# A change to a kernel

A Trainium2 kernel in raw Bass. Each change is traced through the code before it is run; then its result is given, and at the end why.

## The inputs

The reference program's inputs, by name, type and shape:

~~~text
x: float32 [8, 128, 128]
cond_1024: float32 [8, 128]
fside_Bx1x1024x16_0: float32 [8, 1, 128, 16]
L0_cond_router_W: float32 [256, 8]
L0_cond_router_bias: float32 [8]
L0_cond_w1: float32 [128, 256]
L0_cond_w3: float32 [128, 256]
L0_cond_w2: float32 [256, 128]
L0_cond_W1e: float32 [8, 128, 128]
L0_cond_W2e: float32 [8, 128, 128]
L0_ffn_router_w: float32 [8, 128]
L0_ffn_w1: float32 [128, 1536]
L0_ffn_w2: float32 [1536, 128]
L1_cond_W_z: float32 [128, 128]
L1_cond_U_z: float32 [128, 128]
L1_cond_C_z: float32 [128, 128]
L1_cond_b_z: float32 [128]
L1_cond_W_r: float32 [128, 128]
L1_cond_U_r: float32 [128, 128]
L1_cond_C_r: float32 [128, 128]
L1_cond_b_r: float32 [128]
L1_cond_W: float32 [128, 128]
L1_cond_U: float32 [128, 128]
L1_cond_C: float32 [128, 128]
L1_cond_b: float32 [128]
L1_ffn_W1: float32 [8, 128, 512]
L1_ffn_b1: float32 [8, 512]
L1_ffn_W2: float32 [8, 512, 128]
L1_ffn_b2: float32 [8, 128]
L1_ffn_gate_w: float32 [128, 8]
L1_ffn_gate_b: float32 [8]
L1_ffn_temperature: float32 []
L2_cond_W: float32 [128, 128]
L2_cond_fc_bias: float32 [128]
L2_ffn_gate_w: float32 [128, 8]
L2_ffn_gate_b: float32 [8]
L2_ffn_w1: float32 [8, 128, 512]
L2_ffn_b1: float32 [8, 512]
L2_ffn_w2: float32 [8, 512, 128]
L2_ffn_b2: float32 [8, 128]
L3_cond_Wx: float32 [128, 128]
L3_cond_Wh: float32 [128, 128]
L3_cond_b: float32 [128]
L3_ffn_P_w: float32 [64, 128]
L3_ffn_U1: float32 [12, 64]
L3_ffn_U2: float32 [12, 64]
L3_ffn_U3: float32 [12, 64]
L3_ffn_W1: float32 [12, 512, 128]
L3_ffn_W2: float32 [12, 128, 512]
L3_ffn_b2: float32 [12, 128]
~~~

## The kernel

This version passes the check below. Parts that the changes do not touch are left out, as marked.

~~~python
from contextlib import ExitStack
import concourse.bass as bass
from concourse import mybir
F32 = mybir.dt.float32
F32R = mybir.dt.float32r
ALU = mybir.AluOpType
ACT = mybir.ActivationFunctionType
AX = mybir.AxisListType
P = 128
B, T, D = 8, 128, 128
CT = 32
CHUNKS = T // CT
N = CT * B
TILES = N // P
E = 8
E3 = 12
NR3 = 3
F = 512
Q = F // P
R = 16
# ... lines 21 to 35 left out
UNITS = L0_UNITS[:-HOLD] + layer_units("A", 0) + L0_UNITS[-HOLD:]
# ... lines 37 to 40 left out
SLOTS = len(UNITS) + 2
AT = {u: n for n, u in enumerate(UNITS)}
A_START = AT["A", 0, 0]
C3 = AT["A", 0, CHUNKS - 1]
# ... lines 45 to 49 left out
W1_SLOTS = [AT[stream, i, k] for k in (1, 2) for stream, i in zip("AAABBB", (7, 9, 11, 7, 9, 11))]
# ... lines 51 to 54 left out
DOWNS = [n for n, u in enumerate(UNITS) if fills_y(u)]
def gru_steps(n):
    if n >= A_START:
        return [n - A_START + CT] if n - A_START < (CHUNKS - 1) * CT else []
    return []
def beat(n, quarter):
    g = 4 * (n - GRU_SLOT) + quarter
    if not GRU_SLOT <= n < A_START or g // 3 >= CT or g % 3 == 2:
        return None, None
    return (g // 3, None) if g % 3 == 0 else (None, g // 3)
def rnn_steps(n):
# ... lines 66 to 72 stand in the diff
def x_mid(n):
    names = [(name, unit(n - lag)[2]) for name, lag, place in (
        ("c", 4, ("C", 5)), ("f", 4, ("F", 5)), ("logits", 5, ("C", 5)), ("sum0", 3, ("A", LU - 1)),
        ("sum1", 3, ("B", LU - 1)), ("w0", 6, ("A", 0)), ("w1", 6, ("B", 0))) if unit(n - lag)[:2] == place]
    return names
def x_late(n):
    names = [("mid", m) for m in range(3) if n == MID_SLOT + m // 2]
    names += [("zp", unit(n - 3)[2])] if unit(n - 3)[:2] == ("A", LU - 1) else []
    names += [(name, 0) for name, slot in (("addr", L3_ADDR), ("score", L3_SCORE), ("dw", L3_DW)) if slot == n]
    return names
X = []
for n in range(SLOTS):
    X += x_early(n) + x_mid(n) + x_late(n)
X += [("sum1", CHUNKS - 1)]
M_PRO, M_L3 = 2, 4
U_X, Y_L3 = 2, 2 * E3 // 4
def m_of(*name):
    return M_PRO + X.index(name)
# ... lines 91 to 99 left out
class OwnOrder:
    def __init__(self, engine, sem):
        self.engine, self.sem, self.n = engine, sem, 0
    def __call__(self, instruction):
        instruction.then_inc(self.sem, 1)
        self.n += 1
        self.engine.wait_ge(self.sem, self.n)
def adaln_ffn_program(nc, a, out):
    with ExitStack() as ctx:
        def sb(name, shape, dtype=F32, scope=ctx):
            return scope.enter_context(nc.sbuf_tensor(name, shape, dtype))
# ... lines 111 to 114 left out
        def sem(name):
            return ctx.enter_context(nc.semaphore(name))
        ident = sb("ident", [P, P])
# ... lines 118 to 161 left out
        NG = TILES * NR3 * E3
# ... lines 163 to 173 left out
        scaled = [sb("scaled_hi", [P, E3, N], F32R), None]
        hid3 = [sb("hid3_hi", [P, 2, 512], F32R), None]
        scaled[1] = sb("scaled_lo", [P, E3, N], F32R)
# ... lines 177 to 188 left out
        with ExitStack() as early:
# ... lines 190 to 201 left out
            pair_bias = sb("pair_bias", [40, 4 * D], scope=early)
            cond_pair = sb("cond_pair", [40, D], scope=early)
            l0f_rw_in = sb("l0f_rw_in", [E, D], scope=early)
            b1_in = sb("b1_in", [2 * E * Q, P], scope=early)
# ... lines 206 to 218 stand in the diff
        score = sb("score", [P, NG])
        sig_a = sb("sig_a", [P, NG])
        sig_b = sb("sig_b", [P, NG])
        cmp_a = sb("cmp_a", [P, TILES * E * E])
# ... lines 223 to 227 left out
        comb = sb("comb", [P, NG])
# ... lines 229 to 233 left out
        top = sb("top", [P, E])
        den = sb("den", [P, E])
        okay = sb("okay", [P, E])
        R12 = [score, sig_a, sig_b, rank, mask, gap, top, den]
# ... lines 238 to 243 stand in the diff
        ZR = psum("ZR")
        HH = psum("HH")
        ident_made, consts = sem("ident_made"), sem("consts")
        ld_first, ld_l0f = sem("ld_first"), sem("ld_l0f")
        ld_x, ld_small, ld_l0, ld_late = sem("ld_x"), sem("ld_small"), sem("ld_l0"), sem("ld_late")
        ld_w13 = sem("ld_w13")
        ld_l1, ld_l2, ld_w1, ld_w2 = sem("ld_l1"), sem("ld_l2"), sem("ld_w1"), [sem(f"ld_w2_{third}") for third in range(E3 // 4)]
        u_full, u_free = sem("u_full"), sem("u_free")
        y_full, y_free = sem("y_full"), sem("y_free")
        m_full, m_free = sem("m_full"), sem("m_free")
        e_full, ga_full, gd_full = sem("e_full"), sem("ga_full"), sem("gd_full")
        l3_hid = sem("l3_hid")
        set_up = sem("set_up")
        l0_sig, silu_done = sem("l0_sig"), sem("silu_done")
        gru_zr, gru_gates, gru_rh = sem("gru_zr"), sem("gru_gates"), sem("gru_rh")
        gru_hh, gru_cand, gru_h, gru_keep = sem("gru_hh"), sem("gru_cand"), sem("gru_h"), sem("gru_keep")
        l1_split, z_scaled, pre_full, l2_gelu = sem("l1_split"), sem("z_scaled"), sem("pre_full"), sem("l2_gelu")
        up_hi, up_split = sem("up_hi"), (sem("l1_up_split"), sem("l2_up_split"))
        pair_ready, gru_scaled = sem("pair_ready"), sem("gru_scaled")
        w1_turned, w1_hi, w1_split, w2_hi = sem("w1_turned"), sem("w1_hi"), sem("w1_split"), sem("w2_hi")
# ... lines 264 to 270 stand in the diff
        rnn_pre, rnn_h = sem("rnn_pre"), sem("rnn_h")
        l3_consts, l3_ready, out_done = sem("l3_consts"), sem("l3_ready"), sem("out_done")
        dve_own, pool_own = sem("dve_own"), sem("pool_own")
        W13_LOADS, L0_LOADS, L0F_LOADS, L12_LOADS, W1_LOADS, W2_LOADS = 2, 3, 2, 2, 4, 4
        first_loads = [
            (cond[:, :], a["cond_1024"]),
            (rows[:, 0:E], a["L0_cond_router_bias"].unsqueeze(0)),
            (rows[:, E:2 * E], a["L1_ffn_gate_b"].unsqueeze(0)),
            (rows[:, 2 * E:3 * E], a["L2_ffn_gate_b"].unsqueeze(0)),
            (rows[:, 3 * E:], a["L1_ffn_temperature"].unsqueeze(0)),
# ... lines 281 to 306 left out
        late_loads += [
# ... lines 308 to 310 left out
            (gate_w[:, 1, :], a["L2_ffn_gate_w"]),
            (rnn_b[:, :], a["L3_cond_b"].unsqueeze(1)),
            (l3_b2[0:E3, :], a["L3_ffn_b2"]),
            (rnn_w[:, 0, :], a["L3_cond_Wx"]),
# ... lines 315 to 322 stand in the diff
            return M[m_of(*name) % 2]
        block = ctx.enter_context(nc.Block())
        @block.sync
        def _(sp):
            sp.dma_start(x_in, a["x"].rearrange("b t d -> t b d")).then_inc(ld_x, 16)
            sp.dma_start(l0_w13[:, 0, :], a["L0_cond_w1"]).then_inc(ld_w13, 16)
            sp.dma_start(l0_w13[:, 1, :], a["L0_cond_w3"]).then_inc(ld_w13, 16)
            for dst, src in first_loads:
                sp.dma_start(dst, src).then_inc(ld_first, 16)
            sp.dma_start(l0_up[:, :, :], a["L0_cond_W1e"].rearrange("e c h -> c e h")).then_inc(ld_l0, 16)
            sp.dma_start(l0_w2[:, :, :], a["L0_cond_w2"].rearrange("(q p) d -> p q d", p=P)).then_inc(ld_l0, 16)
            sp.dma_start(l0_dn[:, :, :], a["L0_cond_W2e"].rearrange("e h c -> h e c")).then_inc(ld_l0, 16)
            sp.dma_start(l0f_up[:, :], a["L0_ffn_w1"]).then_inc(ld_l0f, 16)
            sp.dma_start(l0f_dn[:, :, :], a["L0_ffn_w2"].rearrange("(q p) d -> p q d", p=P)).then_inc(ld_l0f, 16)
            for dst, src in address_loads:
                sp.dma_start(dst, src).then_inc(ld_small, 16)
            sp.dma_start(l1_up_raw[:, :, :], a["L1_ffn_W1"].rearrange("e d f -> d e f")).then_inc(ld_l1, 16)
            sp.wait_ge(zeros, 4)
            for dst, src in late_loads:
                sp.dma_start(dst, src).then_inc(ld_late, 16)
            sp.dma_start(l1_dn[:, :, :, :], a["L1_ffn_W2"].rearrange("e (q p) d -> p e q d", p=P)).then_inc(ld_l1, 16)
            sp.dma_start(l2_up_raw[:, :, :], a["L2_ffn_w1"].rearrange("e d f -> d e f")).then_inc(ld_l2, 16)
            sp.dma_start(l2_dn[:, :, :, :], a["L2_ffn_w2"].rearrange("e (q p) d -> p e q d", p=P)).then_inc(ld_l2, 16)
            for b in range(W1_LOADS):
                sp.dma_start(stage[at(b * 32, 32), :].rearrange("p (j d) -> p j d", d=32),
                             a["L3_ffn_W1"].rearrange("e (j p) d -> p (e j) d", p=32)[:, :, at(b * 32, 32)]).then_inc(ld_w1, 16)
            sp.wait_ge(u_full, U_X + AT["A", LU - 1, CHUNKS - 1] + 1)
            for third in range(E3 // 4):
                for b in range(W2_LOADS):
# ... lines 352 to 358 stand in the diff
                        sp.dma_start(out[i * (P // CT) + b, c * CT:(c + 1) * CT, :],
                                     acc_a[b * CT:(b + 1) * CT, i, :]).then_inc(out_done, 16)
            sp.wait_ge(out_done, CHUNKS * B * 16)
        @block.gpsimd
        def _(pool):
            own = OwnOrder(pool, pool_own)
            own(pool.memset(ident[:, :], 0.0))
            pool.affine_select(out=ident[:, :], in_=ident[:, :], compare_op=ALU.not_equal, fill=1.0,
                               base=0, pattern=[[-1, P]], channel_multiplier=1).then_inc(ident_made, 1)
# ... lines 368 to 378 left out
            own(pool.affine_select(out=pair, in_=pair, compare_op=ALU.not_equal, fill=1.0,
                                   base=0, pattern=[[0, CT], [-1, B]], channel_multiplier=1))
            own(pool.affine_select(out=pair, in_=pair, compare_op=ALU.not_equal, fill=1.0,
                                   base=-32, pattern=[[0, CT], [-1, B]], channel_multiplier=1))
            rm = rank_mask[:, 0:B]
            own(pool.affine_select(out=rm, in_=rm, compare_op=ALU.is_ge, fill=0.0,
                                   base=0, pattern=[[-R, B]], channel_multiplier=1))
            pool.affine_select(out=rm, in_=rm, compare_op=ALU.is_ge, fill=0.0,
                               base=R - 1, pattern=[[R, B]], channel_multiplier=-1).then_inc(consts, 1)
            for t, n in ((earlier8, E), (earlier12, E3)):
                pool.affine_select(out=t[:, :, :], in_=t[:, :, :], compare_op=ALU.is_gt, fill=0.0,
                                   base=0, pattern=[[1, n], [-1, n]], channel_multiplier=0).then_inc(consts, 1)
            pool.wait_ge(m_free, m_of("mid", 1) + 1)
# ... lines 392 to 394 left out
            nc.gpsimd.tensor_tensor(out=pair_w[32:40, :], in0=pair_bias[32:40, :], in1=pair_w[32:40, :],
                                    op=ALU.subtract).then_inc(pair_ready, 1)
            pool.wait_ge(pair_ready, 1)
            pool.wait_ge(ld_late, 16 * LATE)
            nc.gpsimd.tensor_scalar(gru_u[:, 2, :], gru_u[:, 2, :], 0.5, None, ALU.mult).then_inc(gru_scaled, 1)
            pool.wait_ge(gru_scaled, 1)
            for e in range(E):
# ... lines 402 to 404 left out
                nc.gpsimd.tensor_tensor(out=l1_up_lo[:, e, :], in0=l1_up_raw[:, e, :], in1=l1_up_hi[:, e, :],
                                        op=ALU.subtract).then_inc(up_split[0], 1)
            pool.wait_ge(up_split[0], E)
            def gru_keep_of(step):
                h = h_gru[:, at((step - 1) % (2 * CT) * B, B)]
                if step:
                    pool.wait_ge(gru_h, step)
                pool.wait_ge(gru_gates, 2 * step + 2)
                own(nc.gpsimd.tensor_scalar(zh[:, :], zr_s[:, 0, :], -0.5, 0.5, ALU.mult, ALU.add))
                nc.gpsimd.tensor_tensor(out=keep[:, :], in0=zh[:, :], in1=h, op=ALU.mult).then_inc(gru_keep, 1)
# ... lines 415 to 429 stand in the diff
                                        in1=scaled[0][:, 2 * j:2 * j + 2, :].rearrange("p e n -> p (e n)"),
                                        op=ALU.subtract).then_inc(scaled_all, 1)
            def hidden_low(c, half):
                pool.wait_ge(l3_hid_hi, 2 * c + half + 1)
                nc.gpsimd.tensor_tensor(out=hid3[1][:, half, :], in0=gated[:, half, :], in1=hid3[0][:, half, :],
                                        op=ALU.subtract).then_inc(l3_hid_all, 1)
            for j in POOL_FIRST:
                scaled_low(0, j)
            for c in range(CHUNKS - 1):
# ... lines 439 to 442 left out
            for half in range(2):
                hidden_low(CHUNKS - 1, half)
        @block.scalar
        def _(sc):
            for dst, src in small_loads:
                if dst is small_loads[3][0]:
                    sc.wait_ge(zeros, 1)
                sc.dma_start(dst, src).then_inc(ld_small, 16)
            sc.wait_ge(ident_made, 1)
            nc.scalar.activation(table[:, :], ident[:, 0:1], ACT.Tanh)
            sc.wait_ge(u_full, 2)
            nc.scalar.activation(xT.rearrange("d (t b) -> d b t", b=B)[:, 4:8, :],
                                 U[1][:, :].rearrange("d (b t) -> d b t", b=4), ACT.Copy).then_inc(u_free, 1)
            def sigmoid_c():
                sc.wait_ge(m_free, M_PRO)
                nc.scalar.activation(sig_a[:, 0:T * B // P * E], score[:, 0:T * B // P * E], ACT.Sigmoid).then_inc(l0_sig, 1)
            def mid_copies(n):
                if n == MID_SLOT + 1:
                    m = bank_of("mid", 0)
                    sc.wait_ge(m_full, m_of("mid", 0) + 1)
                    nc.scalar.activation(l2_uT[:, :], m[:, 0:P], ACT.Copy)
                    nc.scalar.activation(l2_wT[:, :], m[:, P:2 * P], ACT.Copy).then_inc(m_free, 1)
                if n == MID_SLOT + 2:
                    m = bank_of("mid", 2)
                    sc.wait_ge(m_full, m_of("mid", 2) + 1)
                    sc.wait_ge(m_free, m_of("mid", 1) + 1)
                    nc.scalar.activation(b1T[:, :], m[:, 0:2 * E * Q], ACT.Copy)
                    nc.scalar.activation(l3_pT[:, :], m[:, 128:128 + DA], ACT.Copy)
                    nc.scalar.activation(l3_uT[:, :], m[0:DA, 256:256 + NR3 * E3], ACT.Copy).then_inc(m_free, 1)
            def gru_gates_of(step):
                sc.wait_ge(gru_zr, 2 * step + 1)
                nc.scalar.activation(zr_s[:, 1, :], HH[:, at(step % CT * B, B)], ACT.Tanh, scale=0.5).then_inc(gru_gates, 1)
                sc.wait_ge(gru_zr, 2 * step + 2)
                nc.scalar.activation(zr_s[:, 0, :], ZR[:, at(step % CT * B, B)], ACT.Tanh, scale=0.5).then_inc(gru_gates, 1)
            def gru_cand_of(step):
                sc.wait_ge(gru_hh, step + 1)
                nc.scalar.activation(cand[:, :], HH[:, at(N + step % CT * B, B)], ACT.Tanh).then_inc(gru_cand, 1)
            def rnn_step(step):
                sc.wait_ge(rnn_pre, step + 1)
                nc.scalar.activation(h3[:, at((step + 1) * B, B)], ZR[:, at(step % CT * B, B)], ACT.Tanh,
                                     bias=rnn_b[:, 0:1]).then_inc(rnn_h, 1)
            def hidden(n):
# ... lines 485 to 487 left out
                sc.wait_ge(u_full, U_X + n + 1)
                if (stream, i) == ("C", 0):
                    nc.scalar.activation(act[:, :], U[n % 2][:, :], ACT.Tanh, scale=0.5).then_inc(e_full, 1)
                elif stream == "C":
                    nc.scalar.activation(gated[:, n % 4, :], U[n % 2][:, :], ACT.Gelu).then_inc(ga_full, 1)
                elif stream == "F":
                    nc.scalar.activation(relu[:, i % 2, :], U[n % 2][:, :], ACT.Relu).then_inc(relu_done, 1)
# ... lines 495 to 500 left out
            def square_l0(n):
                stream, i, k = unit(n)
                if stream == "F":
                    sc.wait_ge(relu_done, k * 6 + i + 1)
                    nc.scalar.activation(gated[:, n % 4, :], relu[:, i % 2, :], ACT.Square).then_inc(ga_full, 1)
            def sigmoid_l0(n):
                if n in SIG_SLOT:
                    sc.wait_ge(m_free, m_of("logits", SIG_SLOT.index(n)) + 1)
                    nc.scalar.activation(sig_a[:, 0:TILES * E], score[:, 0:TILES * E], ACT.Sigmoid).then_inc(l0_sig, 1)
            def table_of(func):
                nc.scalar.activation(table[:, :], ident[:, 0:1], func)
            def softmax_tanh(count, n, r=R12):
                sc.wait_ge(soft_gap, count)
                nc.scalar.activation(r[1][:, 0:n], r[5][:, 0:n], ACT.Tanh, scale=0.5).then_inc(soft_tanh, 1)
            def routing(n):
# ... lines 516 to 518 left out
                if n == L3_SCORE + 2:
                    softmax_tanh(2 * CHUNKS, TILES * NR3 * E3, R3)
            def l2_input(n):
                if unit(n - 4)[:2] == ("A", LU - 1):
                    k = unit(n - 4)[2]
                    sc.wait_ge(pre_full, k + 1)
                    nc.scalar.activation(l2_in[:, :], bank_of("zp", k)[:, 0:N], ACT.Gelu).then_inc(l2_gelu, 1)
            def up_high(n):
                for l in range(2):
                    if n not in UP_HI_SLOTS[l]:
                        continue
                    e = UP_HI_SLOTS[l].index(n)
                    if e == 0:
                        sc.wait_ge((ld_l1, ld_l2)[l], 16 * L12_LOADS)
                        if l == 1:
# ... lines 534 to 540 stand in the diff
                if n - 1 in AHEAD:
                    scaled_first_high(AHEAD.index(n - 1))
                if n in W1_SLOTS:
                    e = W1_SLOTS.index(n)
                    sc.wait_ge(w1_turned, e + 1)
                    nc.scalar.activation(l3_up[0][:, e, :], l3_up_turned[:, e, :], ACT.Copy).then_inc(w1_hi, 1)
                if 0 <= n - W2_SLOT < E3:
                    e = n - W2_SLOT
                    sc.wait_ge(w2_turned, e + 1)
                    nc.scalar.activation(l3_dn[0][:, e, :, :], l3_dn_turned[:, e, :, :], ACT.Copy).then_inc(w2_hi, 1)
            for n in range(A_START):
                for quarter in range(4):
                    gates, cand_step = beat(n, quarter)
                    if gates is not None:
                        gru_gates_of(gates)
                    if cand_step is not None:
# ... lines 557 to 579 left out
            for n in range(A_START, SLOTS):
# ... lines 581 to 588 left out
                l3_high(n - 1)
                for step in rnn[1:]:
                    rnn_step(step)
                sigmoid_l0(n)
# ... lines 593 to 602 stand in the diff
                        step(half * 8 + s)
                    if half == 0 and route_next:
                        softmax_tanh(2 * CHUNKS + c + 2, TILES * NR3 * E3, R3)
                    sc.wait_ge(u_full, U0_L3 + c * 2 + half + 1)
                    sc.wait_ge(y_full, Y0_L3 + c * Y_L3)
# ... lines 608 to 615 stand in the diff
            l3(CHUNKS - 1, idle, False)
        @block.vector
        def _(dve):
            own = OwnOrder(dve, dve_own)
            v = nc.vector
            def tt(out, in0, in1, op):
                return v.tensor_tensor(out=out, in0=in0, in1=in1, op=op)
            def ts(out, in0, s1, op0, s2=None, op1=None):
                if op1 is None:
# ... lines 625 to 628 left out
            def grp(t, g, n):
                return t[:, 0:g * n].rearrange("p (g n) -> p g n", g=g)
            def over(t, g, n):
                return t[:, 0:g].unsqueeze(2).to_broadcast([P, g, n])
# ... lines 633 to 646 left out
            def rank_mask_top(g, n, k, room, r=R12, parts=range(2)):
                score, sig_a, sig_b, rank, mask, gap, top, den = r
# ... lines 649 to 654 left out
            def top_mask(scores, g, n, k, room):
                rank_compare(scores, g, n, room)
                rank_mask_top(g, n, k, room)
            def softmax_gaps(g, n, r=R12):
                score, sig_a, sig_b, rank, mask, gap, top, den = r
                own(v.tensor_reduce(out=top[:, 0:g], in_=grp(score, g, n), axis=AX.X, op=ALU.max))
                tt(grp(gap, g, n), grp(score, g, n), over(top, g, n), ALU.subtract).then_inc(soft_gap, 1)
            def softmax_terms(count, g, n, r=R12):
                m = g * n
                score, sig_a, sig_b, rank, mask, gap, top, den = r
                dve.wait_ge(soft_tanh, count)
                own(ts(sig_b[:, 0:m], sig_a[:, 0:m], -1.0, ALU.mult, 1.0, ALU.add))
                own(v.reciprocal(sig_b[:, 0:m], sig_b[:, 0:m]))
                own(stt(sig_a[:, 0:m], sig_a[:, 0:m], 1.0, sig_b[:, 0:m], ALU.add, ALU.mult))
            def softmax_combine(g, n, comb_to, r=R12):
                m = g * n
                score, sig_a, sig_b, rank, mask, gap, top, den = r
# ... lines 672 to 684 stand in the diff
                h = h_of(step - 1)
                dve.wait_ge(gru_gates, 2 * step + 1)
                if step:
                    dve.wait_ge(gru_h, step)
                stt(rh[:, :], zr_s[:, 1, :], 1.0, h, ALU.add, ALU.mult).then_inc(gru_rh, 1)
            def gru_update(step):
                dve.wait_ge(gru_cand, step + 1)
                dve.wait_ge(gru_keep, step + 1)
                own(stt(fresh[:, :], zr_s[:, 0, :], 1.0, cand[:, :], ALU.add, ALU.mult))
                stt(h_of(step), fresh[:, :], 0.5, keep[:, :], ALU.mult, ALU.add).then_inc(gru_h, 1)
            def split_l1(step):
                if step % CT not in (CT // 2 + 4, CT - 1):
                    return
                half = step % CT == CT - 1
# ... lines 699 to 703 left out
                tt(l1_x[1][:, cols], src, l1_x[0][:, cols], ALU.subtract).then_inc(l1_split, 1)
            dve.wait_ge(u_full, 1)
            v.tensor_copy(xT.rearrange("d (t b) -> d b t", b=B)[:, 0:4, :],
                          U[0][:, :].rearrange("d (b t) -> d b t", b=4)).then_inc(u_free, 1)
            dve.wait_ge(m_full, 1)
            own(v.tensor_copy(condT[:, :], M[0][:, 0:B]))
            v.tensor_copy(cond_tok[:, :].rearrange("d (t b) -> d t b", b=B),
                          condT[:, :].unsqueeze(1).to_broadcast([P, P // B, B])).then_inc(set_up, 1)
            own(v.tensor_copy(bc[:, :], M[0][:, B:B + 3 * E + 1]))
            v.tensor_copy(l0f_rw[:, :], M[0][:, 64:64 + E]).then_inc(m_free, 1)
# ... lines 714 to 718 left out
            def scores_c():
                dve.wait_ge(m_full, M_PRO)
                own(v.tensor_copy(okay[:, :], M[1][:, SX:SX + E]))
                tt(grp(score, GX, E), grp(M[1], GX, E), okay[:, :].unsqueeze(1).to_broadcast([P, GX, E]), ALU.add).then_inc(m_free, 1)
# ... lines 723 to 736 left out
            def add_expert(j, pieces, part, acc, comb, first=False):
                if part == 0:
                    dve.wait_ge(y_full, j + 1)
# ... lines 740 to 762 left out
            def finish(n):
                stream, i, k = unit(n)
                if (stream, i) == ("C", 0):
                    dve.wait_ge(e_full, k + 1)
                    stt(silu[:, :], act[:, :], 1.0, U[n % 2][:, :], ALU.add, ALU.mult).then_inc(silu_done, 1)
# ... lines 768 to 824 left out
            def turn_w2(n):
# ... lines 826 to 831 left out
                if 0 <= e - 2 < E3:
                    dve.wait_ge(w2_hi, e - 1)
                    tt(l3_dn[1][:, e - 2, :, :], l3_dn_turned[:, e - 2, :, :], l3_dn[0][:, e - 2, :, :],
                       ALU.subtract).then_inc(w2_split, 1)
# ... lines 836 to 843 left out
            def add_layer(n):
                stream, i, k = unit(n)
                if stream and stream in "AB" and i % 2 == 1:
                    j, e = DOWNS.index(n), i // 2
                    acc, comb_l = ((acc_a, comb_a), (acc_b, comb_b))[stream == "B"]
                    if e == 0:
                        dve.wait_ge(comb_ready, routed(int(stream == "B"), k))
                    for part in range(TILES):
                        add_expert(j, [(t * D, t, t, e) for t in range(TILES)], part, acc, comb_l, e == 0)
            def routing_scores(l, k):
                bank = taken(f"logits{l}", k)
                tt(grp(score, TILES, E), grp(bank, TILES, E),
                   bc[:, (1 + l) * E:(2 + l) * E].unsqueeze(1).to_broadcast([P, TILES, E]), ALU.add).then_inc(m_free, 1)
                dve.wait_ge(m_free, m_of(f"logits{l}", k) + 1)
# ... lines 858 to 860 left out
            def layer_sums(n):
                stream, i, k = unit(n - 3)
                if (stream, i) == ("A", LU - 1):
                    x = x1[:, at(k * N, N)]
                    tt(x, x, taken("sum0", k)[:, 0:N], ALU.add).then_inc(m_free, 1)
                    tt(z1m[:, :].rearrange("p (t b) -> p t b", b=B), taken("zp", k)[:, N:].rearrange("p (t b) -> p t b", b=B),
                       rank_mask[:, 0:B].unsqueeze(1).to_broadcast([P, CT, B]), ALU.mult).then_inc(z_scaled, 1)
                if (stream, i) == ("B", LU - 1):
                    tt(x3[:, at(k * N, N)], x1[:, at(k * N, N)], taken("sum1", k)[:, 0:N], ALU.add).then_inc(m_free, 1)
                stream, i, k = unit(n - 4)
                if (stream, i) == ("A", LU - 1):
                    dve.wait_ge(l2_gelu, k + 1)
                    own(v.tensor_copy(l2_x[0][:, :], l2_in[:, :]))
                    tt(l2_x[1][:, :], l2_in[:, :], l2_x[0][:, :], ALU.subtract).then_inc(m_free, 1)
            def routing(n):
                for l, stream in enumerate("AB"):
                    for back in (0, 1, 2, 3, 4, 6):
# ... lines 878 to 890 left out
                        if back == 6:
                            v.tensor_copy((combT_a, combT_b)[l][0:E, :], taken(f"w{l}", k)[0:E, 0:N]).then_inc(m_free, 1)
            def l3_gather(c):
                dve.wait_ge(rnn_h, (c + 1) * CT)
# ... lines 895 to 899 left out
            def l3_address(idx, bank):
                dve.wait_ge(m_full, idx + 1)
                v.tensor_copy(addr, bank[0:DA, 0:N]).then_inc(m_free, 1)
            GR = TILES * NR3
            def l3_scores(idx, bank):
                dve.wait_ge(m_full, idx + 1)
                v.tensor_copy(R3[0][:, :], bank[:, 0:GR * E3]).then_inc(m_free, 1)
                dve.wait_ge(m_free, idx + 1)
                softmax_gaps(GR, E3, R3)
            def l3_compare(parts=range(3)):
                rank_compare(R3[0], GR, E3, (l3_cmp_a, l3_cmp_b), parts)
            def l3_mask(parts=range(2)):
# ... lines 912 to 920 stand in the diff
                if n == L3_SCORE:
# ... lines 922 to 941 stand in the diff
                if n == L3_SCORE + 6:
                    softmax_terms(2 * CHUNKS, GR, E3, R3)
# ... lines 944 to 949 stand in the diff
                    if gates is not None:
                        gru_reset(gates)
                    if cand_step is not None:
                        gru_update(cand_step)
# ... lines 954 to 968 left out
            for n in range(A_START, SLOTS):
# ... lines 970 to 990 left out
                    add_layer(n - 3)
                up_low(n)
                turn_w1(n)
                turn_w2(n)
# ... lines 995 to 1019 stand in the diff
                if route_next:
                    l3_gather(c + 1)
                    l3_address(m0, M[0])
                    l3_scores(m0 + 1, M[1])
                    l3_compare()
                    l3_mask()
                    softmax_terms(2 * CHUNKS + 2 + c, GR, E3, R3)
                    softmax_combine(GR, E3, comb, R3)
                sums = m0 + 2 if route_next else m0
# ... lines 1029 to 1031 left out
                v.tensor_copy(acc_a[:, :, :], by_tile(M[0])).then_inc(m_free, 1)
                dve.wait_ge(m_free, sums + 1)
                if route_next:
                    l3_residual(c + 1)
                    l3_weights(m0 + 3, M[1])
                for i in range(TILES):
                    for g in range(E3 // 4):
                        j = i * (E3 // 4) + g
                        dve.wait_ge(y_full, y0 + j + 1)
# ... lines 1041 to 1054 left out
        def _(pe):
            def mm(out, lhsT, rhs, start=True, stop=True, shared=False):
                return nc.tensor.matmul(out, lhsT, rhs, start=start, stop=stop, skip_group_check=shared)
# ... lines 1058 to 1063 left out
            def wait_m(idx):
                pe.wait_ge(m_free, idx - 1)
# ... lines 1066 to 1075 left out
            for i in range(2):
                for b in range(4):
                    last = nc.tensor.transpose(U[i][:, b * T:(b + 1) * T], x_in[:, 4 * i + b, :], ident[:, :])
                last.then_inc(u_full, 1)
            keep_busy(3)
            def router_c():
# ... lines 1082 to 1085 left out
                mm(M[0][:, 64:64 + E], l0f_rw_in[:, :], ident[0:E, 0:E]).then_inc(m_full, 1)
# ... lines 1087 to 1091 left out
            def bank(*name):
                wait_m(m_of(*name))
                return bank_of(*name)
            def later_set_up():
# ... lines 1096 to 1098 left out
                nc.tensor.transpose(m[:, P:2 * P], l2_w_in[:, :], ident[:, :]).then_inc(m_full, 1)
# ... lines 1100 to 1195 left out
            def down(n, halves=(0, 1)):
# ... lines 1197 to 1219 left out
                if 1 in halves:
                    last.then_inc(y_full, 1)
            def logits(n):
# ... lines 1223 to 1225 left out
                if stream == "A":
                    pe.wait_ge(gru_h, (k + 1) * CT)
                    m, x = bank("logits0", k), h_gru[:, at(k % 2 * N, N)]
                else:
                    pe.wait_ge(m_free, m_of("zp", k) + 1)
# ... lines 1231 to 1234 left out
            def sums_l0(n):
                stream, i, k = unit(n - 4)
                if (stream, i) == ("C", 5):
                    pe.wait_ge(y_free, DOWNS.index(n - 4) + 1)
                    transpose_tiles(bank("c", k), acc_a)
                if (stream, i) == ("F", 5):
                    pe.wait_ge(y_free, DOWNS.index(n - 4) + 1)
                    transpose_tiles(bank("f", k), acc_b)
                stream, i, k = unit(n - 5)
                if (stream, i) == ("C", 5):
                    pe.wait_ge(m_free, m_of("c", k) + 1)
# ... lines 1246 to 1249 left out
            def layer_sum(n):
# ... lines 1251 to 1255 left out
                pe.wait_ge(m_free, m_of(f"w{l}", k) + 1)
                mm(m[:, 0:N], b2[l][:, :], (combT_a, combT_b)[l][:, :], True, False, True)
                pe.wait_ge(y_free, DOWNS.index(n - 3) + 1)
# ... lines 1259 to 1266 left out
            def l2_inner(n):
                if unit(n - 3)[:2] == ("A", LU - 1):
# ... lines 1269 to 1271 left out
                    pe.wait_ge(m_free, m_of("sum0", k) + 1)
                    mm(m[:, 0:N], l2_wT[:, :], x, False, False, True)
                    mm(m[:, N:], l2_v[:, :], x, False, True, True).then_inc(m_full, 1)
            def comb_transposed(n):
                for l, stream in enumerate("AB"):
                    if unit(n - 6)[:2] == (stream, 0):
                        k = unit(n - 6)[2]
                        m = bank(f"w{l}", k)
                        pe.wait_ge(comb_ready, routed(l, k))
                        for t in range(TILES):
                            last = mm(m[0:E, t * P:(t + 1) * P], (comb_a, comb_b)[l][:, t * E:(t + 1) * E], ident[:, :])
# ... lines 1283 to 1285 left out
            def l3_address(c, idx, bank):
                pe.wait_ge(l3_ready, 2 * c + 1)
                wait_m(idx)
                mm(bank[0:DA, 0:N], l3_pT[:, :], l3_in).then_inc(m_full, 1)
            def l3_scores(addr_idx, idx, bank):
                wait_m(idx)
                pe.wait_ge(m_free, addr_idx + 1)
                for i in range(TILES):
                    last = mm(bank[:, i * NR3 * E3:(i + 1) * NR3 * E3], addr[:, i * P:(i + 1) * P], l3_uT[:, :])
                last.then_inc(m_full, 1)
            def l3_weights(c, idx, bank):
# ... lines 1297 to 1315 stand in the diff
                if n == L3_SCORE:
# ... lines 1317 to 1327 stand in the diff
                    if gates is not None:
                        gru_gates_of(gates)
                    if cand_step is not None:
                        gru_cand_of(cand_step)
# ... lines 1332 to 1343 left out
            for n in range(A_START, SLOTS):
# ... lines 1345 to 1351 left out
                for step in rnn[:1]:
                    if step % CT == 0:
                        rnn_inputs(step // CT)
# ... lines 1355 to 1357 left out
                l2_pre(n)
                comb_transposed(n)
                down(n - 2)
                for step in rnn[1:]:
# ... lines 1362 to 1371 stand in the diff
                for half in range(2):
                    for h in range(2):
                        for e in range(E3):
                            if half == h == 0 and e % 2 == 0:
                                if c:
                                    pe.wait_ge(scaled_all, (c - 1) * (E3 // 2) + len(POOL_FIRST) + e // 2 + 1)
# ... lines 1378 to 1380 left out
                            last = mm3(U[half][:, h * N:(h + 1) * N], [w[:, e, q * P:(q + 1) * P] for w in l3_up],
                                       [x[:, e, :] for x in scaled], e == 0, e == E3 - 1)
                            if h == 1 and e == E3 - 1:
                                last.then_inc(u_full, 1)
                            n += 1
                            if n % 3 == 0:
                                step(n // 3 - 1)
                            if n == 8 and route_next:
                                l3_address(c + 1, m0, M[0])
                            if n == 14 and route_next:
# ... lines 1391 to 1396 stand in the diff
                last.then_inc(m_full, 1)
                if route_next:
                    l3_weights(c + 1, m0 + 3, M[1])
                if c == 0:
                    pe.wait_ge(w2_split, E3)
                n = 0
                for i in range(TILES):
                    for g in range(E3 // 4):
                        j = i * (E3 // 4) + g
                        pe.wait_ge(y_free, y0 + j - 1)
                        for q in range(2 * Q):
# ... lines 1408 to 1413 left out
                                last = mm(Y[j % 2][:, :].rearrange("p (e d) -> p e d", e=4), hid, l3_dn[side][:, 4 * g:4 * g + 4, b, :], q == side == 0, q == 2 * Q - 1)
                            if q == 2 * Q - 1:
                                last.then_inc(y_full, 1)
                            if q % 2 == 1:
# ... lines 1418 to 1427 stand in the diff
                l3(c, lambda s, c=c: rnn_step((c + 2) * CT + s), True)
            l3(2, idle, True)
            l3(CHUNKS - 1, idle, False)
_INS = ["x", "cond_1024", "fside_Bx1x1024x16_0", "L0_cond_router_W", "L0_cond_router_bias", "L0_cond_w1", "L0_cond_w3",
        "L0_cond_w2", "L0_cond_W1e", "L0_cond_W2e", "L0_ffn_router_w", "L0_ffn_w1", "L0_ffn_w2", "L1_cond_W_z",
# ... lines 1433 to 1451 left out
~~~

## The check

Each version is built for the chip and then run in the instruction-level simulator with its race detector on. The run must end, and the outputs must be finite and agree with the reference within bounds. A version can fail by a data race, a semaphore race, a deadlock, NaN or inf, wrong values, a read of memory that it has not written, or a refusal by the build. The simulator fills memory that was never written with NaN and refuses most reads of bytes that still belong to an earlier tile.

## Change 1, to the kernel above

~~~diff
--- before.py
+++ after.py
@@ -66,7 +66,7 @@
     return [2 * (n - C3), 2 * (n - C3) + 1] if C3 <= n < C3 + CT else []
 L3_ADDR, L3_SCORE, L3_DW, W2_SLOT = [C3 + CT // 2 + i for i in (0, 1, 9, 6)]
 POOL_FIRST = [0, 1, 2, 4]
-AHEAD = [C3 + CT - 4 + 2 * j for j in range(3)]
+AHEAD = [C3 + CT - 4 + j for j in range(E3 // 2)]
 def x_early(n):
     stream, i, k = unit(n)
     return [("logits0", k)] if (stream, i) == ("A", 0) else [("logits1", k)] if (stream, i) == ("B", 0) else []
@@ -206,13 +206,12 @@
             l2_w_in = sb("l2_w_in", [P, P], scope=early)
             l3_p_in = sb("l3_p_in", [DA, D], scope=early)
         l2_up_hi = sb("l2_up_hi", [P, E, F], F32R)
-        sel_expert = sb("sel_expert", [P, E3, P], F32R)
-        dwT, dwT_third = sb("dwT", [P, N], F32R), sb("dwT_third", [P, N])
-        spread = sb("spread", [P, TILES, 44])
+        l3_bc = sb("l3_bc", [P, N, E3])
+        dwT_third = sb("dwT_third", [P, N])
         l3_in, x3_c, addr = sb("l3_in", [P, N])[:, :], sb("x3_c", [P, N])[:, :], sb("addr", [DA, N])[:, :]
         l3_cmp_b = sb("l3_cmp_b", [P, NG * E3])
         l3_weighted = sb("l3_weighted", [P, 2, 512])
-        sb("room", [P, 1384])
+        sb("room", [P, 192])
         up, dn = ((l1_up_hi, l1_up_lo), (l2_up_hi, l2_up_lo)), (l1_dn, l2_dn)
         weighted = gated[:, 2:4, :]
         R3 = [sb(name + "_3", [P, NG]) for name in "score sig_a sig_b rank mask gap top den".split()]
@@ -238,6 +237,7 @@
         combT_a = sb("combT_a", [P, N])
         combT_b = sb("combT_b", [P, N])
         pair_w = sb("pair_w", [P, 4 * D], F32R)
+        dw1 = nc.dram_tensor("dw1", (CHUNKS, N, E3), F32, kind="Internal").ap()
         U = [psum("U0"), psum("U1")]
         Y = [psum("Y0"), psum("Y1")]
         M = [psum("M0"), psum("M1")]
@@ -264,7 +264,7 @@
         w2_turned, w2_split = sem("w2_turned"), sem("w2_split")
         zeros, scaled_odd = sem("zeros"), sem("scaled_odd")
         soft_gap, soft_tanh, comb_ready = sem("soft_gap"), sem("soft_tanh"), sem("comb_ready")
-        b_full, b_free = sem("b_full"), sem("b_free")
+        dw_stored, dw_loaded, weighted_full = sem("dw_stored"), sem("dw_loaded"), sem("weighted_full")
         scaled_hi, scaled_all = sem("scaled_hi"), sem("scaled_all")
         l3_hid_hi, l3_hid_all = sem("l3_hid_hi"), sem("l3_hid_all")
         relu_done = sem("relu_done")
@@ -315,8 +315,6 @@
             (rnn_w[:, 1, :], a["L3_cond_Wh"]),
         ]
         FIRST, SMALL, LATE = len(first_loads), len(small_loads) + len(address_loads), len(late_loads)
-        def broadcast_bank(c, j):
-            return HH if c == 0 and j < len(AHEAD) else (HH, U[1])[j % 2]
         def low_of(j):
             return (scaled_all, POOL_FIRST.index(j) + 1) if j in POOL_FIRST else (scaled_odd, (j - 1) // 2)
         def bank_of(*name):
@@ -352,7 +350,21 @@
                     sp.dma_start(w2_raw[at(b * 32, 32), at(third * 4, 4), :, :, :].rearrange("p e j q h -> p (e j) (q h)"),
                                  a["L3_ffn_W2"].rearrange("e (j o) h -> o (e j) h", o=32)
                                  [:, at(third * 16, 16), at(b * P, P)]).then_inc(ld_w2[third], 16)
+            def spread_weights(c):
+                sp.wait_ge(comb_ready, 2 * CHUNKS + c + (c > 0))
+                sp.dma_start(dw1[c, :, :].rearrange("(i p) e -> p i e", p=P),
+                             comb[:, :].rearrange("p (i r e) -> p i r e", i=TILES, r=NR3)[:, :, 0, :]).then_inc(dw_stored, 16)
+                sp.wait_ge(dw_stored, 16 * (c + 1))
+                if c:
+                    sp.wait_ge(weighted_full, c * (E3 // 2))
+                else:
+                    sp.wait_ge(u_full, U_X + AT["B", 0, CHUNKS - 1] + 1)
+                sp.dma_start(l3_bc[:, :, :].rearrange("p n e -> p (n e)"),
+                             dw1[c, :, :].rearrange("n e -> (n e)").unsqueeze(0).to_broadcast([P, N * E3])).then_inc(dw_loaded, 16)
+            spread_weights(0)
             for c in range(CHUNKS):
+                if c < CHUNKS - 1:
+                    spread_weights(c + 1)
                 for i in range(TILES):
                     sp.wait_ge(y_free, Y0_L3 + c * Y_L3 + (i + 1) * E3 // 4)
                     for b in range(P // CT):
@@ -415,15 +427,11 @@
             for step in range(T):
                 gru_keep_of(step)
             pool.wait_ge(y_full, DOWNS.index(AT["F", 5, CHUNKS - 1]) + 1)
-            for t in (dwT[:, :].bitcast(F32), dwT_third[:, :], spread[:, :, :]):
-                pool.memset(t, 0.0).then_inc(l3_consts, 1)
-            own(pool.memset(sel_expert[:, :, :].bitcast(F32), 0.0))
-            own(pool.affine_select(out=sel_expert[:, :, :], in_=sel_expert[:, :, :], compare_op=ALU.not_equal, fill=1.0,
-                                   base=0, pattern=[[-1, E3], [0, P]], channel_multiplier=1))
-            pool.affine_select(out=sel_expert[:, :, :], in_=sel_expert[:, :, :], compare_op=ALU.not_equal, fill=1.0,
-                               base=-32, pattern=[[-1, E3], [0, P]], channel_multiplier=1).then_inc(l3_consts, 1)
+            pool.memset(dwT_third[:, :], 0.0).then_inc(l3_consts, 1)
             def scaled_low(c, j):
                 pool.wait_ge(scaled_hi, c * (E3 // 2) + j + 1)
+                if c == 0:
+                    pool.wait_ge(y_full, DOWNS.index(AT["B", 2 * j + 1, CHUNKS - 1]) + 1)
                 source = weighted if c else l3_weighted
                 nc.gpsimd.tensor_tensor(out=scaled[1][:, 2 * j:2 * j + 2, :].rearrange("p e n -> p (e n)"),
                                         in0=source[:, j % 2, :],
@@ -534,7 +542,8 @@
                             sc.wait_ge(y_full, DOWNS.index(AT["C", 5, CHUNKS - 1]) + 1)
                     nc.scalar.activation(up[l][0][:, e, :], (l1_up_raw, l2_up_raw)[l][:, e, :], ACT.Copy).then_inc(up_hi, 1)
             def scaled_first_high(j):
-                sc.wait_ge(b_free, j + 1)
+                sc.wait_ge(weighted_full, j + 1)
+                sc.wait_ge(u_full, U_X + AT["B", 2 * j + 1, CHUNKS - 1] + 1)
                 nc.scalar.activation(scaled[0][:, 2 * j:2 * j + 2, :].rearrange("p e n -> p (e n)"), l3_weighted[:, j % 2, :],
                                      ACT.Copy).then_inc(scaled_hi, 1)
             def l3_high(n):
@@ -593,10 +602,15 @@
                 routing(n)
                 square_l0(n)
                 up_high(n)
-            for j in range(len(AHEAD), E3 // 2):
-                scaled_first_high(j)
+            for n in range(SLOTS, AHEAD[-1] + 3):
+                if n - 2 in AHEAD:
+                    scaled_first_high(AHEAD.index(n - 2))
             def idle(*_):
                 pass
+            def scaled_high(c, j):
+                sc.wait_ge(weighted_full, c * (E3 // 2) + j + 1)
+                nc.scalar.activation(scaled[0][:, 2 * j:2 * j + 2, :].rearrange("p e n -> p (e n)"), weighted[:, j % 2, :],
+                                     ACT.Copy).then_inc(scaled_hi, 1)
             def l3(c, step, route_next):
                 for half in range(2):
                     for s in range(8):
@@ -608,8 +622,14 @@
                     nc.scalar.activation(gated[:, half, :], U[half][:, :], ACT.Gelu).then_inc(l3_hid, 1)
                     sc.wait_ge(l3_hid, 2 * c + half + 1)
                     nc.scalar.activation(hid3[0][:, half, :], gated[:, half, :], ACT.Copy).then_inc(l3_hid_hi, 1)
-                for s in range(16, CT):
-                    step(s)
+                n = 0
+                for j in range(E3 // 2 + 1):
+                    for q in range(4 if j < E3 // 2 else 0):
+                        n += 1
+                        if n % 3 != 0:
+                            step(16 + n - n // 3 - 1)
+                    if route_next and j:
+                        scaled_high(c + 1, j - 1)
             for c in range(2):
                 l3(c, lambda s, c=c: rnn_step((c + 2) * CT + s), True)
             l3(2, idle, True)
@@ -672,13 +692,7 @@
                 own(tt(sig_a[:, 0:m], sig_a[:, 0:m], mask[:, 0:m], ALU.mult))
                 own(v.tensor_reduce(out=den[:, 0:g], in_=grp(sig_a, g, n), axis=AX.X, op=ALU.add))
                 own(v.reciprocal(den[:, 0:g], den[:, 0:g]))
-                last = tt(grp(comb_to, g, n), grp(sig_a, g, n), over(den, g, n), ALU.mult)
-                if comb_to is comb:
-                    own(last)
-                    first_r = comb[:, :].rearrange("p (i r e) -> p i r e", i=TILES, r=NR3)[:, :, 0, :]
-                    v.tensor_copy(spread[:, :, 0:E3], first_r)
-                    last = v.tensor_copy(spread[:, :, 32:32 + E3], first_r)
-                last.then_inc(comb_ready, 1)
+                tt(grp(comb_to, g, n), grp(sig_a, g, n), over(den, g, n), ALU.mult).then_inc(comb_ready, 1)
             def h_of(step):
                 return h_gru[:, at(step % (2 * CT) * B, B)]
             def gru_reset(step):
@@ -912,9 +926,7 @@
                 rank_mask_top(GR, E3, 3, (l3_cmp_a, l3_cmp_b), R3, parts)
             def l3_weights(idx, bank):
                 dve.wait_ge(m_full, idx + 1)
-                own(v.tensor_copy(dwT[0:44, :], bank[0:44, 0:N]))
-                tt(dwT[32:44, :], bank[32:44, 0:N], dwT[32:44, :], ALU.subtract)
-                v.tensor_copy(dwT_third[0:E3, :], bank[0:E3, N:]).then_inc(m_free, 1)
+                v.tensor_copy(dwT_third[0:E3, :], bank[0:E3, 0:N]).then_inc(m_free, 1)
             def taken_late(n):
                 if n == L3_ADDR:
                     l3_address(m_of("addr", 0), bank_of("addr", 0))
@@ -922,20 +934,27 @@
                     l3_scores(m_of("score", 0), bank_of("score", 0))
                 if n == L3_DW:
                     l3_weights(m_of("dw", 0), bank_of("dw", 0))
+            def bc_of(j):
+                return l3_bc[:, :, 2 * j:2 * j + 2].rearrange("p n e -> p e n")
             def l3_scale_first(j):
-                dve.wait_ge(b_full, j + 1)
-                bank = broadcast_bank(0, j)
+                if j == 0:
+                    dve.wait_ge(dw_loaded, 16)
                 if j >= 2:
                     dve.wait_ge(*low_of(j - 2))
-                tt(l3_weighted[:, j % 2, :].rearrange("p (e n) -> p e n", e=2), bank[:, :].rearrange("p (e n) -> p e n", e=2),
-                   l3_in.unsqueeze(1).to_broadcast([P, 2, N]), ALU.mult).then_inc(b_free, 1)
+                tt(l3_weighted[:, j % 2, :].rearrange("p (e n) -> p e n", e=2), bc_of(j),
+                   l3_in.unsqueeze(1).to_broadcast([P, 2, N]), ALU.mult).then_inc(weighted_full, 1)
+            def l3_low_first(j):
+                dve.wait_ge(scaled_hi, j + 1)
+                dve.wait_ge(y_full, DOWNS.index(AT["B", 2 * j + 1, CHUNKS - 1]) + 1)
+                tt(scaled[1][:, 2 * j:2 * j + 2, :].rearrange("p e n -> p (e n)"), l3_weighted[:, j % 2, :],
+                   scaled[0][:, 2 * j:2 * j + 2, :].rearrange("p e n -> p (e n)"), ALU.subtract).then_inc(scaled_odd, 1)
             def l3_first(n):
                 if n == L3_ADDR:
                     l3_gather(0)
                     l3_residual(0)
                 if n - L3_SCORE in (1, 2, 3):
                     if n == L3_SCORE + 1:
-                        dve.wait_ge(l3_consts, 3)
+                        dve.wait_ge(l3_consts, 1)
                     l3_compare((n - L3_SCORE - 1,))
                 if n - L3_SCORE in (4, 5):
                     l3_mask((n - L3_SCORE - 4,))
@@ -944,6 +963,8 @@
                     softmax_combine(GR, E3, comb, R3)
                 if n - 1 in AHEAD:
                     l3_scale_first(AHEAD.index(n - 1))
+                if n - 3 in AHEAD and AHEAD.index(n - 3) not in POOL_FIRST:
+                    l3_low_first(AHEAD.index(n - 3))
             for n in range(A_START):
                 for quarter in range(4):
                     gates, cand_step = beat(n, quarter)
@@ -995,25 +1016,19 @@
                 for step in steps:
                     split_l1(step)
             def l3_scale(c, j):
-                dve.wait_ge(b_full, c * (E3 // 2) + j + 1)
-                bank = broadcast_bank(c, j)
                 done = c * (E3 // 2) + j
+                if j == 0:
+                    dve.wait_ge(dw_loaded, 16 * (c + 1))
                 dve.wait_ge(scaled_all, done - 1 - E3 // 2 + len(POOL_FIRST))
-                tt(weighted[:, j % 2, :].rearrange("p (e n) -> p e n", e=2), bank[:, :].rearrange("p (e n) -> p e n", e=2),
-                   l3_in.unsqueeze(1).to_broadcast([P, 2, N]), ALU.mult).then_inc(b_free, 1)
-                dve.wait_ge(b_free, done + 1)
-                v.tensor_copy(scaled[0][:, 2 * j:2 * j + 2, :].rearrange("p e n -> p (e n)"),
-                              weighted[:, j % 2, :]).then_inc(scaled_hi, 1)
+                tt(weighted[:, j % 2, :].rearrange("p (e n) -> p e n", e=2), bc_of(j),
+                   l3_in.unsqueeze(1).to_broadcast([P, 2, N]), ALU.mult).then_inc(weighted_full, 1)
             add_layer(len(UNITS) - 1)
-            def l3_low_first(j):
-                dve.wait_ge(scaled_hi, j + 1)
-                tt(scaled[1][:, 2 * j:2 * j + 2, :].rearrange("p e n -> p (e n)"), l3_weighted[:, j % 2, :],
-                   scaled[0][:, 2 * j:2 * j + 2, :].rearrange("p e n -> p (e n)"), ALU.subtract).then_inc(scaled_odd, 1)
             layer_sums(len(UNITS) + 2)
-            for j in range(len(AHEAD), E3 // 2):
-                l3_scale_first(j)
-                if j not in POOL_FIRST:
-                    l3_low_first(j)
+            for n in range(SLOTS, AHEAD[-1] + 4):
+                if n - 1 in AHEAD:
+                    l3_scale_first(AHEAD.index(n - 1))
+                if n - 3 in AHEAD and AHEAD.index(n - 3) not in POOL_FIRST:
+                    l3_low_first(AHEAD.index(n - 3))
             def l3(c, route_next):
                 m0, y0 = M0_L3 + c * M_L3, Y0_L3 + c * Y_L3
                 own(v.tensor_copy(mix2[:, :, :], comb[:, :].rearrange("p (i r e) -> p i r e", i=TILES, r=NR3)[:, :, 1, :]))
@@ -1297,19 +1312,9 @@
                 pe.wait_ge(comb_ready, 2 * CHUNKS + c + (c > 0))
                 wait_m(idx)
                 for i in range(TILES):
-                    mm(bank[0:44, i * P:(i + 1) * P], spread[:, i, :], ident[:, :])
-                for i in range(TILES):
                     w = (i * NR3 + 2) * E3
-                    last = mm(bank[0:E3, N + i * P:N + (i + 1) * P], comb[:, w:w + E3], ident[:, :])
+                    last = mm(bank[0:E3, i * P:(i + 1) * P], comb[:, w:w + E3], ident[:, :])
                 last.then_inc(m_full, 1)
-            def l3_broadcast(c, j):
-                if c == 0 and 0 < j <= len(AHEAD):
-                    pe.wait_ge(b_free, j)
-                elif c or j:
-                    pe.wait_ge(b_free, c * (E3 // 2) + j - 1)
-                for h in range(2):
-                    last = mm(broadcast_bank(c, j)[:, h * N:(h + 1) * N], sel_expert[:, 2 * j + h, :], dwT[:, :])
-                last.then_inc(b_full, 1)
             def l3_first(n):
                 if n == L3_ADDR:
                     l3_address(0, m_of("addr", 0), bank_of("addr", 0))
@@ -1317,11 +1322,6 @@
                     l3_scores(m_of("addr", 0), m_of("score", 0), bank_of("score", 0))
                 if n == L3_DW:
                     l3_weights(0, m_of("dw", 0), bank_of("dw", 0))
-                if n in AHEAD:
-                    if n == AHEAD[0]:
-                        pe.wait_ge(l3_consts, 4)
-                        pe.wait_ge(m_free, m_of("dw", 0) + 1)
-                    l3_broadcast(0, AHEAD.index(n))
             for n in range(A_START):
                 for quarter in range(4):
                     gates, cand_step = beat(n, quarter)
@@ -1362,10 +1362,7 @@
                     rnn_step(step)
                 l2_inner(n)
                 l3_first(n)
-            l3_broadcast(0, len(AHEAD))
             layer_sum(len(UNITS) + 2)
-            for j in range(len(AHEAD) + 1, E3 // 2):
-                l3_broadcast(0, j)
             def l3(c, step, route_next):
                 m0, y0 = M0_L3 + c * M_L3, Y0_L3 + c * Y_L3
                 n = 0
@@ -1391,6 +1388,9 @@
                                 l3_scores(m0, m0 + 1, M[1])
                 pe.wait_ge(l3_ready, 2 * c + 2)
                 wait_m(m0 + 2 if route_next else m0)
+                if c == 0:
+                    pe.wait_ge(l3_consts, 1)
+                    pe.wait_ge(m_free, m_of("dw", 0) + 1)
                 for i in range(TILES):
                     mm(M[0][:, i * D:(i + 1) * D], dwT_third[:, i * P:(i + 1) * P], l3_b2[:, :], True, False)
                     last = mm(M[0][:, i * D:(i + 1) * D], x3_c[:, i * P:(i + 1) * P], ident[:, :], False, True)
@@ -1418,10 +1418,6 @@
                                 n += 1
                                 if n % 3 != 0:
                                     step(16 + n - n // 3 - 1)
-                        if route_next:
-                            if j == 0:
-                                pe.wait_ge(m_free, m0 + 4)
-                            l3_broadcast(c + 1, j)
             pe.wait_ge(w1_split, E3)
             for c in range(2):
                 rnn_inputs(c + 2)
~~~

### Trace

1. Hunks, in order.
- `AHEAD` becomes six slots. With A0 = C3+CT-4 they are A0..A0+5; before they were A0, A0+2, A0+4.
- SBUF: `sel_expert`, `dwT` and `spread` go, `l3_bc` [P, N, E3] comes, `room` shrinks.
- DRAM `dw1` is added. Semaphores `b_full`/`b_free` give way to `dw_stored`, `dw_loaded`, `weighted_full`. `broadcast_bank` goes.
- SP: `spread_weights(c)` stores `comb` to `dw1` and loads it back broadcast into `l3_bc`.
- Pool: only `dwT_third` is zeroed. `scaled_low` gains a `y_full` wait for c == 0.
- Act: `scaled_first_high` waits are replaced, a tail loop is added, and `scaled_high` is added in `l3`.
- DVE: the combine loses `spread`, and `l3_weights` keeps only the third term. `l3_scale_first` reads `bc_of(j)`. `l3_low_first` moves into slots at lag 3, and a tail loop is added.
- PE: broadcasts and `sel_expert` waits go. `l3_consts` and `m_free` waits move before the `dwT_third` matmul.

2. Space. Removed per partition: `sel_expert` 12*128*4 = 6144, `dwT` 256*4 = 1024, `spread` 2*44*4 = 352, `room` (1384-192)*4 = 4768. The sum is 12288. Added: `l3_bc` 256*12*4 = 12288. The total is unchanged. `l3_in`, `l3_cmp_b` and `l3_weighted` move up 4768 bytes over the early scope, whose full list is left out, so that aliasing cannot be closed from the print.

3. Does the DRAM round trip order itself? SP issues the store with `then_inc(dw_stored, 16)`, then runs `sp.wait_ge(dw_stored, 16 * (c + 1))` before the load. The Trainium skill's DMA page says the full increment means the data has landed. Only one store is in flight at a time, so 16, 32, 48 and 64 are unambiguous. Row n = i*128+p matches the old column `i*P` + p.

4. Is `comb` overwritten while the store reads it? The next combine is in DVE `l3(0)`, after `l3_scale_first(0)` waited `dve.wait_ge(dw_loaded, 16)`. That load follows the completed store. For later chunks `l3_scale(c, 0)` waits `dw_loaded` 16*(c+1), so store 1 is done before the combine in `l3(1)`. Ordered.

5. Is `l3_bc` reloaded under a reader? Load 1 waits `weighted_full` 6, load 2 waits 12, load 3 waits 18. Each scale increments once, six per chunk, on DVE only. Ordered. SP waits for the chunk 1 combine before issuing chunk 0's output DMAs. That combine in DVE `l3(0)` precedes the residual and down sums, and its printed inputs need no output of chunk 0. No cycle shows there.

6. Access patterns: `bc_of(j)` is [P, 2, N] with steps 1 and 12 elements, SBUF fp32, partitions from dim 0. It is legal on DVE. The broadcast load repeats its source only, which the DMA rules allow.

7. Act for c >= 1: `scaled_high(c+1, j-1)` overwrites `scaled[0]`. Act has already waited for both `u_full` counts of chunk c, so PE's reads are done. Pool's `scaled_low` waits `scaled_hi`, so it follows Act. For c=1, j=2, DVE waits `scaled_all` 8-1-6+4 = 5, which is the four first-chunk lows plus `scaled_low(1,0)`. That frees `weighted` slot 0 of both readers.

8. Now the first-chunk pipeline on DVE, by slot. In `l3_first(n)` and in the tail loop alike, the order of the two calls is
`if n - 1 in AHEAD: l3_scale_first(...)` and then `if n - 3 in AHEAD and ... not in POOL_FIRST: l3_low_first(...)`.
- n = A0+1: scale 0. It waits `dw_loaded` 16.
- n = A0+2: scale 1.
- n = A0+3: scale 2. `low_of(0)` = (`scaled_all`, 1), from Pool. n-3 = A0 is index 0, in POOL_FIRST, so DVE makes no low.
- n = A0+4: scale 3. `low_of(1)` = (`scaled_all`, 2), from Pool.
- n = A0+5: scale 4. `low_of(2)` = (`scaled_all`, 3), from Pool.
- n = A0+6: scale 5, then low 3, since A0+6-3 = A0+3 is index 3.

9. What does scale 5 wait for? `if j >= 2: dve.wait_ge(*low_of(j - 2))` gives `low_of(3)`. As 3 is not in `POOL_FIRST = [0, 1, 2, 4]`, the result is (`scaled_odd`, (3-1)//2) = (`scaled_odd`, 1).

10. Who raises `scaled_odd` to 1? The printed increment is in `l3_low_first`, ending `ALU.subtract).then_inc(scaled_odd, 1)`, called for j = 3 and j = 5. The call for j = 3 is issued in this same slot A0+6, after `l3_scale_first(5)`. DVE's stream therefore holds wait(`scaled_odd` >= 1) ahead of the only instruction that can satisfy it.

11. Could an earlier slot have run low 3? Slot A0+5 gives n-3 = A0+2, index 2, a Pool index. No. Could the slot-loop/tail boundary reorder the pair? If A0+6 < SLOTS both calls are in `l3_first`; otherwise both are in `for n in range(SLOTS, AHEAD[-1] + 4)`, with upper bound A0+9. The order is the same in both. Could another unit increment it? Pool's `scaled_low` increments `scaled_all`. The old tail ran scale 3, low 3, scale 4, scale 5, so the count of 1 stood before scale 5's wait. That fits `low_of(3)` meaning low 3 alone.

12. Consequences: DVE stops before scale 5. `weighted_full` stays at 5, so Act's `scaled_first_high(5)` waits for 6 and never proceeds, and SP's `spread_weights(1)` waits for 6 as well. Pool can do low 4, since scale 4 was issued, but nothing from Pool touches `scaled_odd`. PE's first L3 up groups need the low of pair 3 and cannot end. No engine can release DVE.

13. Remaining: `dwT_third` is zeroed before DVE's write through `l3_consts` 1, waited at L3_SCORE+1 ahead of L3_DW. PE's moved `m_free` wait covers its read. The new `u_full`/`y_full` waits name last-chunk B units, and the storage that `scaled` reuses is in lines left out.

14. Weighing: the self-wait on DVE at slot A0+6 is met on every schedule and does not depend on any hidden line's timing. A race through the shifted aliases is only possible, with nothing printed to show one. The builder's acceptance of `kind="Internal"` is unconfirmed, but its form matches the other DRAM tensors. The forecast is a hang: DVE waits for `scaled_odd` 1, which only its own later `l3_low_first(3)` would give.

Verdict before the run: it deadlocks (chance of passing: 3 in 100).

### Result

The version deadlocked.

~~~text
DeadlockException: Deadlock detected!
simulate(): machine quiescent with 50 timeline(s) still parked — deadlock:
  core 0 I-112: parked on SemWait { wait: SyncWait { sync_type: semaphore, id: 154, ant_name: Some("comb_ready"), wait_mode: sem_ge_imm, wait_value: Some(10), wait_reg: None }, receive_overhead_ns: 0 }
  core 0 I-2511: parked on SemWait { wait: SyncWait { sync_type: semaphore, id: 157, ant_name: Some("weighted_full"), wait_mode: sem_ge_imm, wait_value: Some(6), wait_reg: None }, receive_overhead_ns: 4 }
  core 0 I-4920: parked on SemWait { wait: SyncWait { sync_type: semaphore, id: 151, ant_name: Some("scaled_odd"), wait_mode: sem_ge_imm, wait_value: Some(1), wait_reg: None }, receive_overhead_ns: 7 }
  core 0 I-8346: parked on SemWait { wait: SyncWait { sync_type: semaphore, id: 118, ant_name: Some("y_free"), wait_mode: sem_ge_imm, wait_value: Some(106), wait_reg: None }, receive_overhead_ns: 29 }
[cut]
~~~

## Trying a fix

Step 10 found this fault. The parked wait on `scaled_odd` 1 is `low_of(3)`, and scale 5 stands ahead of low 3 in DVE's slot A0+6. `weighted_full` 6 on I-2511 follows from it; step 12 gave SP that wait, but likely `comb_ready` 10 is where SP parks.

~~~diff
--- before.py
+++ after.py
@@ -962,8 +962,8 @@
                     softmax_terms(2 * CHUNKS, GR, E3, R3)
                     softmax_combine(GR, E3, comb, R3)
+                if n - 3 in AHEAD and AHEAD.index(n - 3) not in POOL_FIRST:
+                    l3_low_first(AHEAD.index(n - 3))
                 if n - 1 in AHEAD:
                     l3_scale_first(AHEAD.index(n - 1))
-                if n - 3 in AHEAD and AHEAD.index(n - 3) not in POOL_FIRST:
-                    l3_low_first(AHEAD.index(n - 3))
             for n in range(A_START):
                 for quarter in range(4):
@@ -1026,8 +1026,8 @@
             layer_sums(len(UNITS) + 2)
             for n in range(SLOTS, AHEAD[-1] + 4):
+                if n - 3 in AHEAD and AHEAD.index(n - 3) not in POOL_FIRST:
+                    l3_low_first(AHEAD.index(n - 3))
                 if n - 1 in AHEAD:
                     l3_scale_first(AHEAD.index(n - 1))
-                if n - 3 in AHEAD and AHEAD.index(n - 3) not in POOL_FIRST:
-                    l3_low_first(AHEAD.index(n - 3))
             def l3(c, route_next):
                 m0, y0 = M0_L3 + c * M_L3, Y0_L3 + c * Y_L3
~~~

Low 3 needs `scaled_hi` 4, which Act gives at its slot A0+5 from scale 3, issued by DVE at A0+4. It then raises `scaled_odd` to 1 before scale 5 waits for it. Low 5 stays at A0+8, after scale 5 and Act's copy at A0+7. No count and no space total changes. The remaining risk is a race that the deadlock hid, in the shifted early-scope aliases or the storage that `scaled` reuses, whose lines are left out. Chance of passing: 80 in 100.

The patched version passed the check.

The run confirms that the queue order alone caused the deadlock and that no further fault stops the check; the patched version was not run on a chip. The patch cures the fault. Scale 5 already had to wait for low 3, so no overlap is lost, and all of change 1 stays. `SLOTS` decides which hunk covers slot A0+6, and neither hunk was tested alone. The printed code shows no other place to mend.

## Why change 1 failed

The deciding rule comes from the code: one queue must not hold a wait ahead of the only increment that can meet it. The kernel before the change had the same wait, but its tail ran scale 3 and low 3 before scale 5, which protected these lines. A chip would hang too: the Trainium skill's PSUM page calls VectorE's queue strict FIFO.

The trace in hindsight. The forecast was right. Steps 8 to 11 decided it, with the exact wait and value.

Step 12 is false where it says "SP's `spread_weights(1)` waits for 6 as well". That function first waits for the chunk 1 combine, which lies in DVE's `l3(0)`, so SP never reached the 6. Its PE sentence, "PE's first L3 up groups need the low of pair 3 and cannot end", names a later obstacle: the parked wait is `y_free` 106, likely before those groups.

The builder accepted `kind="Internal"`, which settles step 14's doubt. No other DRAM tensor's declaration is printed, so that step's match of form rests on left-out lines. The alias doubt of step 2 and the `scaled` storage of step 13 rest on left-out lines. The patched version passed with both unchanged, in the simulator only.

To carry over. When a software pipeline is widened so that two stages of different lag fall in one slot of one engine, list that engine's calls for the slot in order and check that no wait precedes the only increment that can meet it, including increments of the same engine.
